# A change to a kernel

A Trainium2 kernel in raw Bass. Each change is traced through the code before it is run; then its result is given, and at the end why.

## The inputs

The reference program's inputs, by name, type and shape:

~~~text
x: float32 [4, 64, 128, 128]
L0_conv_w_qkv: float32 [128, 64]
L0_conv_gamma1: float32 [128]
L0_conv_beta1: float32 [128]
L0_conv_pos_relative: float32 [16, 255]
L0_conv_gate_qr: float32 [1]
L0_conv_gate_kr: float32 [1]
L0_conv_gate_v_pos: float32 [1]
L0_conv_gate_v: float32 [1]
L0_conv_gamma_att: float32 [24]
L0_conv_beta_att: float32 [24]
L0_conv_gamma_v: float32 [16]
L0_conv_beta_v: float32 [16]
L1_conv_weight: float32 [64, 64, 3, 3]
L1_conv_pg_weight: float32 [27, 64, 3, 3]
L1_conv_pg_bias: float32 [27]
L2_conv_weight_loc: float32 [64, 64, 3, 3]
L2_conv_weight_L: float32 [64, 64, 9, 9]
L2_conv_bias_loc: float32 [64]
L2_conv_bias_ro: float32 [64]
L2_conv_eps_w: float32 [64, 64, 9]
L2_conv_eps_b: float32 [64]
L3_conv_W1: float32 [64, 64]
L3_conv_b1: float32 [64]
L3_conv_W2: float32 [576, 64]
L3_conv_b2: float32 [576]
L3_conv_alpha: float32 []
~~~

## The kernel

This version passes the check below. Parts that the changes do not touch are left out, as marked.

~~~python
import concourse.bass as bass
from concourse import mybir
from contextlib import ExitStack
import numpy as np
F32 = mybir.dt.float32
BF16 = mybir.dt.bfloat16
I32 = mybir.dt.int32
ALU = mybir.AluOpType
ACT = mybir.ActivationFunctionType
AX = mybir.AxisListType
B, C, H, W = 4, 64, 128, 128
HW = H * W
HALF = H // 2
HEADS, QK, VD = 8, 4, 8
O2 = 128
KK = 9
STEPS = 5
NSEQ = 8
# ... lines 19 to 23 left out
V_GV, V_BV, V_PGB, V_BLOC, V_BRO, V_EPSB, V_B1, V_B2, V_ALPHA, V_W, V_EPS, NVEC = 12, 14, 16, 17, 18, 19, 20, 21, 30, 31, 32, 33
class Steps:
    def __init__(self, eng, sem, start=0):
        self.eng, self.sem, self.start, self.n = eng, sem, start, 0
    def add(self, ins):
        ins.then_inc(self.sem, 1)
        self.n += 1
# ... lines 31 to 35 left out
class Env:
    def __init__(self, nc, ctx):
        self.nc, self.ctx, self.count, self.of_layer = nc, ctx, 0, []
    def sem(self, name):
        self.count += 1
        self.of_layer.append(self.nc.alloc_semaphore(f"{name}_{self.count}"))
        return self.of_layer[-1]
# ... lines 43 to 49 left out
    def sb(self, name, shape, dt=F32):
        return self.ctx.enter_context(self.nc.sbuf_tensor(name, shape, dt))
def load_constants(env, const_dram):
    nc = env.nc
    loaded = env.loaded = env.ctx.enter_context(nc.semaphore("const_loaded"))
    env.loads = 16 * len(const_dram)
# ... lines 56 to 63 left out
    here, stated, link = env.sem("half_loaded0"), env.sem("half_stated"), env.sem("stats_chain")
# ... lines 65 to 90 left out
def group_norm(env, layer):
    nc = env.nc
    moments, summed, var_ready, rooted, link = (env.sem(n) for n in ("gn_moments", "gn_summed", "gn_var", "gn_root", "gn_chain"))
    with (
        nc.sbuf_tensor(f"gn_t{layer}", [128, 4, B], F32) as t,
        nc.psum_tensor(f"gn_p{layer}", [128, 2 * B], F32) as ps,
# ... lines 97 to 123 left out
def qkv_stats(env, x):
    nc = env.nc
    N = 2048
# ... lines 127 to 129 left out
    normed, projected, rectified, stated, link, rooted = (
        env.sem(n) for n in ("x_normed", "qkv_projected", "qkv_rectified", "qkv_stated", "qkv_chain", "qkv_root"))
    kept = env.sem("stats_kept")
    with (
# ... lines 134 to 138 left out
        nc.psum_tensor("qs_p", [128, 2, N], F32) as ps,
# ... lines 140 to 200 left out
def attention_stats(env, x, posrev, v_dram):
# ... lines 202 to 206 left out
        env.sem(n) for n in ("pos_loaded", "pos_grams", "pos_kept", "bc_made", "bc_kept", "ones_set"))
    staged, projected, evacuated, affine, grammed, used, v_scaled, v_stored, link, plink = (
        env.sem(n) for n in ("group_staged", "group_projected", "group_evacuated", "qk_affine", "grammed", "grams_used",
                             "v_affine", "v_stored", "grams_chain", "v_chain"))
    v_ready = env.sem("v_evacuated")
    v_stored1 = env.sem("v_stored1")
    with ExitStack() as m:
# ... lines 214 to 225 left out
        py = m.enter_context(nc.psum_tensor("as_py", [128, 2, 512], F32))
        pg = m.enter_context(nc.psum_tensor("as_pg", [128, 2, 512], F32))
        pb = m.enter_context(nc.psum_tensor("as_pb", [128, 2, 512], F32))
# ... lines 229 to 271 left out
        def _(act):
            act.wait_ge(ones_set, 4)
            with act.Fori(0, B) as b:
                if True:
                    with act.Fori(0, PER) as i:
                        for s in range(2):
                            u = (b * PER + i) * 2 + s
                            act.wait_ge(grammed, (b * PER + i) * 4)
                            for k in range(2):
                                act.wait_ge(projected, (b * PER + i) * 4 + 2 * s + k + 1)
                                src = py[:, k, :].rearrange("p (n f) -> p n f", n=4)
                                dst = yt[:, s, k, :, :].rearrange("p n (q f) -> p n q f", q=2)[:, :, :, 0:32]
# ... lines 284 to 291 left out
        def _(pe):
# ... lines 293 to 297 left out
            for r in range(8):
# ... lines 299 to 303 left out
                for a in range(8):
                    for j in range(4):
# ... lines 306 to 309 left out
                        last = nc.tensor.matmul(pb[32 * j:32 * j + 32, r % 2, 33 * a + 32:33 * a + 33], w, one[:, :],
                                                start=True, stop=True, tile_position=(0, 32 * j))
                last.then_inc(tables_made, 1)
            with pe.Fori(0, B * PER) as v:
                for s in range(2):
                    for k in range(2):
# ... lines 316 to 319 left out
                        for n in range(4):
                            last = nc.tensor.matmul(py[:, k, 128 * n:128 * n + 128], xw[:, s, k, n, :], env.wqkv[:, :],
                                                    start=True, stop=True)
                        last.then_inc(projected, 1)
                    for k in range(2):
                        pe.wait_ge(affine, v * 4 + 2 * s + k + 1)
                        pe.wait_ge(used, v * 2 + s)
                        for n in range(4):
                            for q in range(2):
                                y = yt[:, s, k, n, 33 * q:33 * q + 33]
                                last = nc.tensor.matmul(pg[32 * n:32 * n + 32, k, 64 * q:64 * q + 33], y[:, 0:32], y,
# ... lines 331 to 391 left out
def attention_scales(env):
    nc = env.nc
    summed, var_ready, rooted, const_ready, const_made, link = (
        env.sem(n) for n in ("mom_summed", "att_var", "att_root", "att_const", "att_const_bc", "att_chain"))
    count = float(B * W * H * H)
    with ExitStack() as m:
        t = m.enter_context(nc.sbuf_tensor("sc_t", [128, 8, 3], F32))
        ps = m.enter_context(nc.psum_tensor("sc_p", [128, 512], F32))
# ... lines 400 to 445 left out
def split_qk(env, x, y1, y2):
    nc = env.nc
    N = 8 * H
    PER = W // 16
    img = [env.sem("image_loaded0"), env.sem("image_loaded1")]
    staged, projected, rectified, scaled, high, rest, middle, low = (
        env.sem(n) for n in ("sp_staged", "sp_projected", "sp_rectified", "sp_scaled", "sp_high", "sp_rest", "sp_middle", "sp_low"))
    stored = [env.sem("parts_stored0"), env.sem("parts_stored1")]
    with ExitStack() as m:
# ... lines 455 to 461 left out
        ps = m.enter_context(nc.psum_tensor("sp_ps", [128, 2, N], F32))
# ... lines 463 to 514 left out
        def _(pe):
            with pe.Fori(0, B * PER) as v:
                for s in range(2):
                    pe.wait_ge(staged, 2 * v + s + 1)
                    pe.wait_ge(rectified, 2 * v)
                    for n in range(2):
                        last = nc.tensor.matmul(ps[:, s, 512 * n:512 * n + 512], env.wqkv[:, :],
# ... lines 522 to 544 left out
def attention(env, posrev, y1, y2, v_dram, av_d, den_d, vp_d):
    nc = env.nc
    N = NSEQ * H
# ... lines 548 to 550 left out
    stored = [env.sem("block_stored0"), env.sem("block_stored1")]
# ... lines 552 to 557 left out
    GROUPS = ((0, 3), (24, 2), (40, 1))
    with ExitStack() as m:
# ... lines 560 to 562 left out
        X = sb("at_x", [128, 2, NH, H])
# ... lines 564 to 577 left out
        rows = lambda y, t0, nt, r0, c: y[t0:t0 + nt, r0:r0 + c * HEADS, :]
        @block.sync
        def _(sp):
# ... lines 581 to 587 left out
            def load(k, s):
                px = bass.ds(k * N, N)
                for g, (r0, nt) in enumerate(GROUPS):
                    sp.dma_start(a[r0:r0 + 8 * nt, s, :, :],
                                 y2[0:nt, :, px].rearrange("t (r h) f -> (t r) h f", h=HEADS)).then_inc(arrived[s], 16)
                    q0 = 64 + r0 // 2
                    sp.dma_start(a[q0:q0 + 4 * nt, s, :, :],
                                 y1[0, 0:nt, :, px].rearrange("t (r h) f -> (t r) h f", h=HEADS)).then_inc(arrived[s], 16)
                    for e in range(nt):
                        sp.dma_start(kb[q0 + 4 * e:q0 + 4 * e + 4, s, :, :],
                                     y1[1, g, :, px].rearrange("(r h) f -> r h f", h=HEADS)).then_inc(arrived[s], 16)
# ... lines 599 to 603 left out
            def store(k, s):
                sp.wait_ge(av_out, 4 * k + 4)
                sp.wait_ge(vp_out, 4 * k + 4)
                for j in range(4):
                    src = o1[32 * j:32 * j + 9, s, :, :]
                    every4 = lambda d: d.rearrange("r (a f) p -> r a f p", f=4)[:, :, j, :]
                    sp.dma_start(every4(av_d[bass.ds(k, 1)].rearrange("o c h n p -> (o c) (h n) p")), src[0:8]
                                 ).then_inc(stored[s], 16)
                    sp.dma_start(every4(den_d[bass.ds(k, 1)].rearrange("o h n p -> o (h n) p")), src[8:9]
                                 ).then_inc(stored[s], 16)
                    sp.dma_start(vp_d[bass.ds(k, 1)].rearrange("o c h n p -> (o c) (h n) p")[:, :, 32 * j:32 * j + 32],
                                 o2[32 * j:32 * j + 8, s, :, :]).then_inc(stored[s], 16)
# ... lines 616 to 644 left out
        def _(pe):
            def qk(k, s, q, ts):
                for t in ts:
# ... lines 648 to 653 left out
                    for e in range(4):
                        nh = 16 * q + 4 * t + e
                        c = slice((nh % NSEQ) * H, (nh % NSEQ) * H + H)
                        last = nc.tensor.matmul(pq[:, t % 2, 128 * e:128 * e + 128], kb[64:88, s, nh // NSEQ, c],
# ... lines 658 to 663 left out
            def transposed(k, s, q, t):
# ... lines 665 to 671 left out
                for e in range(4):
                    nh = 16 * q + 4 * t + e
                    last = nc.tensor.transpose(ptt[:, t % 2, 128 * e:128 * e + 128], X[:, s, nh, :], env.ident[:, :])
# ... lines 675 to 681 left out
            def spread(k, s, q, t):
# ... lines 683 to 688 left out
                for e in range(4):
                    last = nc.tensor.matmul(ptt[:, t % 2, 128 * e:128 * e + 128],
# ... lines 691 to 693 left out
            def times_v(k, s, q, t, prev):
# ... lines 695 to 699 left out
                for j in range(4):
                    nh = 16 * q + 4 * t + j
                    at = ((nh % NSEQ) * HEADS + nh // NSEQ) * 9
                    last = nc.tensor.matmul(pvv[32 * j:32 * j + 9, 0, 128 * t:128 * t + 128], vt[:, s, at:at + 9],
# ... lines 704 to 706 left out
            def times_vpos(k, s, f, prev):
# ... lines 708 to 712 left out
                for i in range(8):
                    for j in range(4):
                        p = 32 * j + 8 * f + i
                        last = nc.tensor.matmul(pvv[32 * j:32 * j + 8, 0, 64 * i:64 * i + 64], pv[:, :, 127 - p],
                                                X[:, s, :, p], start=True, stop=True, tile_position=(0, 32 * j))
                last.then_inc(vp_done, 1)
            def relative(k, s, r):
# ... lines 720 to 724 left out
                for i in range(8):
                    p = 8 * r + i
                    last = nc.tensor.matmul(prr[:, r % 2, 64 * i:64 * i + 64], rel[:, 127 - p:255 - p],
# ... lines 728 to 876 left out
def normalise_attention(env, av_d, den_d, vp_d, zav_d, zvp_d):
    nc = env.nc
    N = 2 * NSEQ * H
    PER = 4
    loaded = [env.sem("nz_loaded0"), env.sem("nz_loaded1")]
    stored = [env.sem("nz_stored0"), env.sem("nz_stored1")]
    den_in, turned, den_out = env.sem("sums_loaded"), env.sem("sums_inverted"), env.sem("sums_stored")
    av_ready, vp_ready, stated, kept, link = (
        env.sem(n) for n in ("nz_av", "nz_vp", "nz_stated", "nz_kept", "nz_chain"))
    summed, var_ready, rooted = env.sem("z_summed"), env.sem("z_var"), env.sem("z_root")
    with ExitStack() as m:
        sb = lambda n, s, d=F32: m.enter_context(nc.sbuf_tensor(n, s, d))
        av, vp, den = sb("nz_av", [128, 2, N]), sb("nz_vp", [128, 2, N]), sb("nz_den", [128, 2, N])
        inv = sb("nz_inv", [128, B, NSEQ * H])
# ... lines 891 to 893 left out
        ps = m.enter_context(nc.psum_tensor("nz_ps", [128, 512], F32))
        block = m.enter_context(nc.Block())
        def load(eng, b, i, s):
            for half in range(2):
                for e in range(2):
                    k = b * 16 + half * 8 + i * 2 + e
                    dst = lambda d: d[64 * half:64 * half + 64, s, e * 1024:e * 1024 + 1024]
                    src = lambda d: d[bass.ds(k, 1)].rearrange("o c h n p -> (o h) c (n p)")
                    eng.dma_start(dst(av), src(av_d)).then_inc(loaded[s], 16)
                    eng.dma_start(dst(vp), src(vp_d)).then_inc(loaded[s], 16)
                    eng.dma_start(dst(den), den_d[bass.ds(k, 1)].rearrange("o h n p -> (o h) (n p)")
                                  .rearrange("h (c f) -> h c f", c=1).broadcast_to([HEADS, VD, NSEQ * H])).then_inc(loaded[s], 16)
# ... lines 906 to 984 left out
def add_attention(env, x, zav_d, zvp_d, x1):
# ... lines 986 to 988 left out
    stored = [env.sem("aa_stored0"), env.sem("aa_stored1")]
    scaled, mixed, summed, stated, aggregated, kept = (
        env.sem(n) for n in ("aa_scaled", "aa_mixed", "aa_summed", "aa_stated", "aa_aggr", "aa_kept"))
    with ExitStack() as m:
# ... lines 993 to 998 left out
        def _(sp):
            def load(b, s):
                for z, d in ((za, zav_d), (zp, zvp_d)):
                    sp.dma_start(z[:, s, :, :], d.rearrange("b s r w p -> b (s r) w p")[bass.ds(b, 1), :, :, P * s:P * s + P]
                                 .rearrange("o r w p -> (o r) w p")).then_inc(loaded[s], 16)
                for half in range(2):
                    sp.dma_start(xs[64 * half:64 * half + 64, s, :, :],
                                 x[bass.ds(b, 1), :, P * s:P * s + P, 64 * half:64 * half + 64].rearrange("o c h w -> (o c) h w")
                                 ).then_inc(loaded[s], 16)
# ... lines 1008 to 1028 left out
        def _(dve):
            with dve.Fori(0, B) as b:
                for s in range(2):
# ... lines 1032 to 1035 left out
                    dve.wait_ge(stored[s], 32 * b)
# ... lines 1037 to 1050 left out
def load_padded(sp, xp, x, b, sem, read=None):
    img = x[bass.ds(b, 1)].rearrange("o c h w -> (o c) h w")
    sp.dma_start(xp[0:64, 1:H + 1, 1:W + 1], img).then_inc(sem, 16)
    sp.dma_start(xp[64:128, 0:H, 1:W + 1], img).then_inc(sem, 16)
# ... lines 1055 to 1063 left out
    for p0, p1, r0, r1 in ((0, 128, 1, H), (0, 64, H, H + 1), (64, 128, 0, 1)):
        v = xp[p0:p1, r0:r1, 1:W + 1]
        c.add(nc.vector.tensor_scalar(v, v, env.gsc[p0:p1, bass.ds(b, 1)], env.gsh[p0:p1, bass.ds(b, 1)], ALU.mult, ALU.add))
def convolve(nc, out, weights, xp, row, steps=None):
    for i in range(6):
        ky, kx = i // 3 * 2, i % 3
        last = nc.tensor.matmul(out, weights[:, i, :], xp[:, bass.ds(row + ky, 4), kx:kx + W], start=(i == 0), stop=(i == 5))
    return last
def deformable(env, x1, pgw, dcw, table, x2):
    nc = env.nc
    G = H // 4
    x_in, wl, cleared, link, normed = (env.sem(n) for n in ("xp_loaded", "dcw_loaded", "borders_cleared", "dc_chain", "xp_normed"))
    xt_done, xt_out, t_stored, z_stored = (env.sem(n) for n in ("xt_done", "xt_out", "table_stored", "table_zeroed"))
    conv_done, conv_out, prt_done, mask_out, idx_ready = (
        env.sem(n) for n in ("offsets_done", "offsets_out", "offsets_turned", "mask_out", "indices_ready"))
# ... lines 1079 to 1081 left out
    st_out, o_done, o_out = (env.sem(n) for n in ("samples_out", "group_done", "group_out"))
    raw_in = [env.sem("raw_loaded0"), env.sem("raw_loaded1")]
# ... lines 1084 to 1086 left out
    with ExitStack() as m:
# ... lines 1088 to 1111 left out
        ps = m.enter_context(nc.psum_tensor("dc_ps", [128, 5, 512], F32))
        block = m.enter_context(nc.Block())
        def pairs(eng, b, params, consume, begin=lambda b: None):
# ... lines 1115 to 1126 left out
        def _(sp):
# ... lines 1128 to 1138 left out
            def begin(b):
                if b:
                    sp.wait_ge(conv_done, b * G)
                sp.dma_start(xp[0:64, 1:H + 1, 1:W + 1], x1[b]).then_inc(x_in, 16)
                sp.dma_start(xp[64:128, 0:H, 1:W + 1], x1[b]).then_inc(x_in, 16)
# ... lines 1144 to 1150 left out
            for b in range(B):
                load_raw = lambda g, s: sp.dma_start(
                    raw[:, s, :], x1.rearrange("b c h w -> b c (h w)")[bass.ds(b, 1), :, bass.ds(g * 512, 512)]
                    .rearrange("o c f -> (o c) f")).then_inc(raw_in[s], 16)
                def params(g, s):
                    load_raw(g, s)
                def consume(g, s):
                    sp.wait_ge(o_out, b * G + g + 1)
# ... lines 1159 to 1182 left out
        def _(act):
# ... lines 1184 to 1192 left out
            for b in range(B):
                def params(g, s):
# ... lines 1195 to 1197 left out
                    nc.scalar.activation(off[0:32, :], pc[:, :], ACT.Identity, bias=env.vecs[0:32, V_PGB:V_PGB + 1]).then_inc(conv_out, 1)
# ... lines 1199 to 1209 left out
        def _(pe):
            pe.wait_ge(wl, 32)
            def begin(b):
                pe.wait_ge(normed, b + 1)
# ... lines 1214 to 1224 left out
            for b in range(B):
# ... lines 1226 to 1235 left out
                def consume(g, s):
# ... lines 1237 to 1245 left out
                    pe.wait_ge(o_out, n)
# ... lines 1247 to 1252 left out
        def _(dve):
# ... lines 1254 to 1270 left out
            def begin(b):
# ... lines 1272 to 1275 left out
                nc.vector.tensor_scalar(base[:, :, :, :], base0[:, :, :, :], 1.0, None, ALU.mult).then_inc(normed, 1)
                dve.wait_ge(normed, b + 1)
                assert c.n == PROLOGUE
            begin(0)
            for b in range(B):
# ... lines 1281 to 1308 left out
                def consume(g, s):
# ... lines 1310 to 1328 left out
                    dve.wait_ge(raw_in[s], (n - s) * 8 + 16)
                    dve.wait_ge(out_st[s], (n - s) * 8)
                    nc.vector.tensor_tensor(xo[:, s, :], po[:, :], raw[:, s, :], ALU.add).then_inc(o_out, 1)
                    dve.wait_ge(o_out, n + 1)
# ... lines 1333 to 1347 left out
def bayes_weights(env, ins, wst, bias):
    nc = env.nc
    loaded, e_ready, e_done, l_done, link = (env.sem(n) for n in ("bw_loaded", "bw_abs", "bw_exp", "bw_ln", "bw_chain"))
    with (
# ... lines 1352 to 1354 left out
        nc.sbuf_tensor("bw_low", [128, KK, KK], F32) as low,
# ... lines 1356 to 1359 left out
    ):
        N = C * KK
        @block.sync
        def _(sp):
            for dst, src in ((L[:, :, :, :], ins["l2_L"]), (loc[:, :, :], ins["l2_loc"]), (eps[:, :, :], ins["l2_eps"]),
                             (low[:, :, :], ins["lower"])):
                sp.dma_start(dst, src).then_inc(loaded, 16)
        @block.scalar
        def _(act):
            act.wait_ge(e_ready, 1)
            nc.scalar.activation(e[:, :], e[:, :], ACT.Exp, scale=-1.0).then_inc(e_done, 1)
# ... lines 1371 to 1405 left out
def convolution(env, ins, x2, x3):
# ... lines 1407 to 1409 left out
    normed, link, conv_done, o_out, stated, kept = (
        env.sem(n) for n in ("cv_x_normed", "cv_chain", "cv_done", "cv_out", "x3_stated", "x3_kept"))
    cleared = env.sem("cv_cleared")
    raw_in = [env.sem("cv_raw_loaded0"), env.sem("cv_raw_loaded1")]
    out_st = [env.sem("x3_stored0"), env.sem("x3_stored1")]
    with ExitStack() as m:
# ... lines 1416 to 1426 left out
        def ahead(eng, load, store):
            load(0, 0)
            with eng.Fori(0, G // 2 - 1) as i:
                load(2 * i + 1, 1)
                store(2 * i, 0)
                load(2 * i + 2, 0)
                store(2 * i + 1, 1)
            load(G - 1, 1)
            store(G - 2, 0)
            store(G - 1, 1)
        @block.sync
        def _(sp):
            def load_image(b):
                sp.wait_ge(cleared, 1)
                sp.dma_start(padded[b % 2][0:64, 1:H + 1, 1:W + 1], x2[b]).then_inc(x_in[b % 2], 16)
                sp.dma_start(padded[b % 2][64:128, 0:H, 1:W + 1], x2[b]).then_inc(x_in[b % 2], 16)
            load_image(0)
            for b in range(B):
# ... lines 1445 to 1448 left out
                def load(g, s):
                    sp.dma_start(raw[:, s, :], flat(x2, b, g)).then_inc(raw_in[s], 16)
                def store(g, s):
                    sp.wait_ge(o_out, b * G + g + 1)
                    sp.dma_start(flat(x3, b, g), xo[:, s, :]).then_inc(out_st[s], 16)
                ahead(sp, load, store)
# ... lines 1455 to 1457 left out
        def _(act):
            act.wait_ge(cleared, 1)
            for b in range(B):
                act.wait_ge(x_in[b % 2], 32 * (b // 2) + 32)
                for p0, p1, r0, r1 in ((0, 128, 1, H), (0, 64, H, H + 1), (64, 128, 0, 1)):
                    v = padded[b % 2][p0:p1, r0:r1, 1:W + 1]
                    nc.scalar.activation(v, v, ACT.Identity, scale=env.gsc[p0:p1, b:b + 1], bias=env.gsh[p0:p1, b:b + 1]
                                         ).then_inc(normed, 1)
        @block.tensor
        def _(pe):
            for b in range(B):
                with pe.Fori(0, G // 2) as i:
                    pe.wait_ge(normed, 3 * b + 3)
                    for s in range(2):
                        pe.wait_ge(o_out, b * G + 2 * i)
                        convolve(nc, po[:, s, :], wst, padded[b % 2], 8 * i + 4 * s).then_inc(conv_done, 1)
        @block.vector
        def _(dve):
            c = Steps(dve, link)
# ... lines 1477 to 1480 left out
            with dve.Fori(0, B) as b:
                with dve.Fori(0, G // 2) as i:
                    for s in range(2):
                        n = b * G + 2 * i + s
                        dve.wait_ge(conv_done, n + 1)
                        dve.wait_ge(raw_in[s], (n - s) * 8 + 16)
                        dve.wait_ge(out_st[s], (n - s) * 8)
                        nc.vector.scalar_tensor_tensor(out=xo[:, s, :], in0=po[:, s, :], scalar=bias[0:64, 0:1], in1=raw[:, s, :],
                                                       op0=ALU.add, op1=ALU.add).then_inc(o_out, 1)
                        dve.wait_ge(kept, n)
                        dve.wait_ge(o_out, n + 1)
                        nc.vector.bn_stats(now[:, s, :], xo[:, s, :]).then_inc(stated, 1)
                        dve.wait_ge(stated, n + 1)
                        nc.vector.tensor_scalar(st[:, :, :].rearrange("p b f -> p (b f)")[:, bass.ds(n * 6, 6)], now[:, s, :],
                                                1.0, None, ALU.mult).then_inc(kept, 1)
            dve.wait_ge(kept, B * G)
            full_moments(env, c, st)
def dynamic_filters(env, ins, x3, out):
# ... lines 1499 to 1505 stand in the diff
    ROWS = CH * R
    UPDATED = (STEPS - 1) * GR
    x_in = [env.sem(f"df_x_loaded{g}") for g in range(GR)]
    copied = [env.sem(f"df_rows_copied{g}") for g in range(GR)]
    w_in, normed, link, raw_in, stored = (env.sem(n) for n in (
        "df_w_loaded", "df_normed", "df_chain", "df_raw_loaded", "df_stored"))
    hidden, active, tapped, product, squared, nadded, sadded = (env.sem(n) for n in (
        "hidden_done", "gelu_done", "tap_done", "product_done", "square_done", "squares_added", "singles_added"))
    ysummed, nsummed, yjoined, njoined = (env.sem(n) for n in (
        "products_summed", "squares_summed", "y_joined", "n_joined"))
    rooted, logged, seeded, checked, scaled, refined, moved, stepout, o_out = (env.sem(n) for n in (
        "norm_done", "norm_logged", "inverse_seeded", "seed_checked", "chunk_scaled", "chunk_refined", "rows_moved",
        "last_step_added", "df_out"))
    negated = env.sem("alpha_negated")
    with ExitStack() as m:
        sb = lambda n, s, d=F32: m.enter_context(nc.sbuf_tensor(n, s, d))
        h = sb("df_h", [128, H + 2, PW])
        w1, wp, ws = sb("df_w1", [128, 128]), sb("df_wp", [128, 3, 128]), sb("df_ws", [128, 3, 128])
        pair = sb("df_pair", [128, 64])
        t = sb("df_t", [128, 2, N])
        inv, alpha = sb("df_inv", [128, CH, N]), sb("df_alpha", [128, 1])
        pr, sq = sb("df_pr", [128, RING, N]), sb("df_sq", [128, RING, N])
        yr, nr = sb("df_y", [128, 2, CH, N]), sb("df_n", [128, 2, CH, N])
        ro, yo = sb("df_raw", [128, CH, N]), sb("df_o", [128, CH, N])
        p1 = m.enter_context(nc.psum_tensor("df_p1", [128, N], F32))
        py = m.enter_context(nc.psum_tensor("df_py", [128, N], F32))
        pn = m.enter_context(nc.psum_tensor("df_pn", [128, N], F32))
        pk = m.enter_context(nc.psum_tensor("df_pk", [128, BANKS, N], F32))
        block = m.enter_context(nc.Block())
        rows = lambda n: n.rearrange("p (r w) -> p r w", w=W)
        top = lambda n: GROUPS[n // CH][2] * ROWS + n % CH * R
        centre = lambda n: h[:, top(n) + 1:top(n) + 1 + R:2, 1:W + 1]
        alternate = lambda x, b, g, s: x[b].rearrange("c (r two) w -> c r two w", two=2)[:, g * ROWS // 2:(g + 1) * ROWS // 2, s, :]
        def shifted(n, k):
            y = top(n) + (k % 2 if k < 6 else 2)
            kx = k // 2 if k < 6 else k - 6
# ... lines 1542 to 1557 stand in the diff
                sp.dma_start(h[64:128, y:y + ROWS:2, 1:W + 1], h[0:64, y + 1:y + 1 + ROWS:2, 1:W + 1]).then_inc(copied[g], 16)
            sp.wait_ge(link, 3)
            for g in range(GR):
                load(0, g)
# ... lines 1562 to 1593 stand in the diff
                    pe.wait_ge(normed, b * GR + g + 1)
                nc.tensor.matmul(p1[:, :], w1[:, :], centre(n), start=True, stop=True).then_inc(hidden, 1)
            def tap(n, k):
                j = KK * n + k
                if k == 0:
                    pe.wait_ge(active, n + 1)
                if j >= BANKS:
                    pe.wait_ge(squared, j - BANKS + 1)
                if k < 6:
                    p = slice(64 * (k % 2), 64 * (k % 2) + 64)
                    nc.tensor.matmul(pk[:, j % BANKS, :], wp[p, k // 2, :], t[p, n % 2, :], start=True, stop=True,
                                     tile_position=(64 * (k % 2), 0)).then_inc(tapped, 1)
                else:
                    nc.tensor.matmul(pk[:, j % BANKS, :], ws[:, k - 6, :], t[:, n % 2, :], start=True, stop=True).then_inc(tapped, 1)
            def sums(n):
                pe.wait_ge(product, KK * n + KK)
                if n:
                    pe.wait_ge(yjoined, n)
                for k in range(6):
                    s = k % 2
                    nc.tensor.matmul(py[64 * s:64 * s + 64, :], pair[:, :], pr[:, (KK * n + k) % RING, :], start=(k < 2), stop=False,
                                     tile_position=(0, 64 * s))
                for s in range(2):
# ... lines 1617 to 1627 stand in the diff
            hid(0)
            for n in range(NC):
                for k in range(6):
                    tap(n, k)
                if n:
                    sums(n - 1)
                if n + 1 < NC:
                    hid(n + 1)
                for k in range(6, KK):
                    tap(n, k)
            sums(NC - 1)
        @block.scalar
        def _(act):
            for dst, src in ((w1[:, :], ins["l3_w1"]), (wp[:, :, :], ins["l3_wp"]), (ws[:, :, :], ins["l3_ws"]), (pair[:, :], ins["pair"])):
                act.dma_start(dst, src).then_inc(w_in, 16)
            def norm(b, g):
                act.wait_ge(x_in[g], 32 * (b + 1))
                v = h[:, g * ROWS + 1:(g + 1) * ROWS + 1:2, 1:W + 1]
                nc.scalar.activation(v, v, ACT.Identity, scale=env.gsc[:, b:b + 1], bias=env.gsh[:, b:b + 1]).then_inc(normed, 1)
            def gelu(n):
# ... lines 1648 to 1650 left out
                nc.scalar.activation(t[:, n % 2, :], p1[:, :], ACT.Gelu, bias=env.vecs[:, V_B1:V_B1 + 1]).then_inc(active, 1)
            def square(n, k):
# ... lines 1653 to 1656 left out
                    act.wait_ge(nsummed, n)
                act.wait_ge(product, j + 1)
                bias = V_B2 + (k // 2 if k < 6 else k - 3)
                nc.scalar.activation(sq[:, j % RING, :], pk[:, j % BANKS, :], ACT.Square, bias=env.vecs[:, bias:bias + 1]
                                     ).then_inc(squared, 1)
            def root(q, i):
                act.wait_ge(njoined, CH * q + 2 * i + 2)
                n = nr[:, q % 2, 2 * i:2 * i + 2, :]
                nc.scalar.activation(n, n, ACT.Sqrt).then_inc(rooted, 1)
# ... lines 1666 to 1673 stand in the diff
                act.wait_ge(logged, 2 * q + i + 1)
                n = inv[:, 2 * i:2 * i + 2, :]
                nc.scalar.activation(n, n, ACT.Exp, scale=-1.0).then_inc(seeded, 1)
            act.wait_ge(env.loaded, env.loads)
            for g in range(GR):
                norm(0, g)
            gelu(0)
            for n in range(NC):
                q, c = n // CH, n % CH
                for k in range(KK):
                    square(n, k)
                    if k == 5 and n + 1 < NC:
# ... lines 1686 to 1692 left out
                    if q >= 2 and (c, k) == (3, 2):
                        b, step, g = GROUPS[q - 2]
                        if step == STEPS - 1 and b + 1 < B:
                            norm(b + 1, g)
            for stage in (root, log, seed):
                for i in range(2):
                    stage(Q - 1, i)
        @block.gpsimd
        def _(pool):
# ... lines 1702 to 1738 stand in the diff
            nc.vector.memset(h[0:64, 0:1, 1:W + 1], 0.0).then_inc(link, 1)
            nc.vector.memset(h[64:128, H:H + 1, 1:W + 1], 0.0).then_inc(link, 1)
            dve.wait_ge(link, 3)
            def join(n):
                q, c = n // CH, n % CH
                dve.wait_ge(ysummed, n + 1)
# ... lines 1745 to 1785 stand in the diff
            for n in range(NC):
                q, c = n // CH, n % CH
                b, step, g = GROUPS[q]
                for k in range(KK):
                    j = KK * n + k
                    if k == 0:
                        dve.wait_ge(copied[g], 32 * (b * STEPS + step + 1))
                        if c == 0 and g:
                            dve.wait_ge(copied[g - 1], 32 * (b * STEPS + step + 1))
                    if k == 6 and c == CH - 1 and g + 1 < GR:
                        dve.wait_ge(copied[g + 1], 32 * (b * STEPS + step + 1))
                    dve.wait_ge(tapped, j + 1)
                    bias = V_B2 + (k // 2 if k < 6 else k - 3)
# ... lines 1799 to 1823 stand in the diff
        env.vecs = env.sb("vecs", [128, NVEC])
        env.mv = env.sb("mv", [128, B, 2])
        env.gsc = env.sb("gsc", [128, B])
        env.gsh = env.sb("gsh", [128, B])
        env.gavg = env.sb("gavg", [128, 128])
        env.ident = env.sb("ident", [128, 128])
        env.headsum = env.sb("headsum", [128, 128])
        env.same_head = env.sb("same_head", [128, 33])
        env.wqkv = env.sb("wqkv", [64, O2])
        env.s1 = env.sb("s1", [128, 1])
        env.t1 = env.sb("t1", [128, 1])
        env.tmp = env.sb("tmp", [128, 16])
        env.mom = env.sb("mom", [128, 3, 2])
        env.hconst = env.sb("hconst", [128, HEADS])
        env.alpha = env.sb("alpha", [64, 2])
        env.ab = env.sb("ab", [64, 4])
        env.vavg = env.sb("vavg", [128, 128])
        env.zc = env.sb("zc", [128, 3])
        env.coef = env.sb("coef", [128, 3])
        load_constants(env, [(env.vecs[:, :], ins["vecs"]), (env.gavg[:, :], ins["gavg"]), (env.ident[:, :], ins["ident"]),
# ... lines 1844 to 1849 left out
        v_dram = nc.dram_tensor("v_t", (B, W // 4, H, 4 * HEADS * 9), F32, kind="Internal").ap()
# ... lines 1851 to 1858 left out
        zav_d = nc.dram_tensor("zav_d", (B, 2, 64, W // 2, H), F32, kind="Internal").ap()
        zvp_d = nc.dram_tensor("zvp_d", (B, 2, 64, W // 2, H), F32, kind="Internal").ap()
        x1 = nc.dram_tensor("x1", (B, C, H, W), F32, kind="Internal").ap()
# ... lines 1862 to 1866 left out
        x2 = nc.dram_tensor("x2", (B, C, H, W), F32, kind="Internal").ap()
# ... lines 1868 to 1870 left out
        x3 = nc.dram_tensor("x3", (B, C, H, W), F32, kind="Internal").ap()
        convolution(env, ins, x2, x3)
        group_norm(env, 3)
        dynamic_filters(env, ins, x3, out)
def layout(i):
# ... lines 1876 to 1879 left out
    vecs = np.zeros((128, NVEC), np.float32)
    vecs[:, V_GAMMA1] = f["L0_conv_gamma1"][order]
    vecs[:, V_BETA1] = f["L0_conv_beta1"][order]
    heads = np.arange(128) % 8
    chead = np.arange(128) % 64 // 8
    for j in range(3):
        vecs[:, V_GATT + j] = f["L0_conv_gamma_att"][8 * j + heads]
        vecs[:, V_BATT + j] = f["L0_conv_beta_att"][8 * j + heads]
    for j in range(2):
        vecs[:, V_GV + j] = f["L0_conv_gamma_v"][8 * j + chead]
        vecs[:, V_BV + j] = f["L0_conv_beta_v"][8 * j + chead]
    for v, n in ((V_GATEQ, "gate_qr"), (V_GATEK, "gate_kr"), (V_GATEV, "gate_v"), (V_GATEVP, "gate_v_pos")):
        vecs[:, v] = f["L0_conv_" + n][0]
    taps = np.array([*range(0, 18, 2), *range(1, 18, 2), *range(18, 27)])
    vecs[:27, V_PGB] = f["L1_conv_pg_bias"][taps]
    vecs[:, V_BLOC] = dup(f["L2_conv_bias_loc"])
    vecs[:, V_BRO] = dup(f["L2_conv_bias_ro"])
    vecs[:, V_EPSB] = dup(f["L2_conv_eps_b"])
    vecs[:, V_B1] = dup(f["L3_conv_b1"])
    tap = lambda k: f["L3_conv_b2"][k::9]
    for kx in range(3):
        vecs[:, V_B2 + kx] = np.concatenate([tap(kx), tap(3 + kx)])
        vecs[:, V_B2 + 3 + kx] = dup(tap(6 + kx))
    vecs[:, V_ALPHA] = f["L3_conv_alpha"]
    vecs[:, V_W] = np.arange(128)
# ... lines 1905 to 1955 left out
~~~

## The check

Each version is built for the chip and then run in the instruction-level simulator with its race detector on. The run must end, and the outputs must be finite and agree with the reference within bounds. A version can fail by a data race, a semaphore race, a deadlock, NaN or inf, wrong values, a read of memory that it has not written, or a refusal by the build. The simulator fills memory that was never written with NaN and refuses most reads of bytes that still belong to an earlier tile.

## Change 1, to the kernel above

~~~diff
--- before.py
+++ after.py
@@ -1499,7 +1499,7 @@
     nc = env.nc
     CH, GR, R = 4, 4, 8
     N = R // 2 * W
-    BANKS, RING = 5, 15
+    BANKS, RING, LAG, ADDS = 5, 15, 6, 4
     GROUPS = [(b, step, g) for b in range(B) for step in range(STEPS) for g in range(GR)]
     Q = len(GROUPS)
     NC = Q * CH
@@ -1542,16 +1542,28 @@
             return h[:, y:y + R:2, kx:kx + W]
         def updates(b, step, g):
             return b * UPDATED + (step - 1) * GR + g + 1
+        def wait_update(eng, n):
+            b, step, g = GROUPS[n // CH]
+            if step < STEPS - 1:
+                eng.wait_ge(moved, CH * updates(b, step + 1, g) - CH + n % CH + 1)
+            else:
+                eng.wait_ge(stepout, CH * (b * GR + g) + n % CH + 1)
         @block.sync
         def _(sp):
             def load(b, g):
                 for s in range(2):
                     sp.dma_start(h[64 * s:64 * s + 64, g * ROWS + 1:(g + 1) * ROWS + 1:2, 1:W + 1], alternate(x3, b, g, s)
                                  ).then_inc(x_in[g], 16)
-            def load_raw(b, g):
-                for s in range(2):
-                    sp.dma_start(ro[64 * s:64 * s + 64, :, :].rearrange("p c (r w) -> p (c r) w", w=W), alternate(x3, b, g, s)
-                                 ).then_inc(raw_in, 16)
+            def piece(x, o):
+                b, g, i = o // (CH * GR), o // CH % GR, o % CH
+                return [(alternate(x, b, g, s)[:, R // 2 * i:R // 2 * i + R // 2, :], slice(64 * s, 64 * s + 64)) for s in range(2)]
+            def load_raw(o):
+                for src, p in piece(x3, o):
+                    sp.dma_start(rows(ro[p, o % CH, :]), src).then_inc(raw_in, 16)
+            def store(o):
+                sp.wait_ge(o_out, o + 1)
+                for dst, p in piece(out, o):
+                    sp.dma_start(dst, rows(yo[p, o % CH, :])).then_inc(stored, 16)
             def copy(g):
                 y = g * ROWS
                 sp.dma_start(h[0:64, y + 2:y + 2 + ROWS:2, 1:W + 1], h[64:128, y + 1:y + 1 + ROWS:2, 1:W + 1]).then_inc(copied[g], 16)
@@ -1562,32 +1574,36 @@
             for g in range(GR):
                 sp.wait_ge(normed, g + 1)
                 copy(g)
+            for o in range(CH):
+                load_raw(o)
             for b, step, g in GROUPS:
-                if step == STEPS - 2 and g == 0:
-                    load_raw(b, 0)
                 if step < STEPS - 1:
                     sp.wait_ge(moved, CH * updates(b, step + 1, g))
                     copy(g)
-                else:
+                    continue
+                for i in range(CH):
+                    o = CH * (b * GR + g) + i
+                    store(o)
+                    if o + CH < CH * B * GR:
+                        load_raw(o + CH)
+                    if i == 1 and g and b + 1 < B:
+                        sp.wait_ge(normed, (b + 1) * GR + g)
+                        copy(g - 1)
+                if b + 1 < B:
                     sp.wait_ge(stepout, CH * (b * GR + g + 1))
-                    if b + 1 < B:
-                        load(b + 1, g)
-                    sp.wait_ge(o_out, CH * (b * GR + g + 1))
-                    for s in range(2):
-                        sp.dma_start(alternate(out, b, g, s), yo[64 * s:64 * s + 64, :, :].rearrange("p c (r w) -> p (c r) w", w=W)
-                                     ).then_inc(stored, 16)
-                    if g + 1 < GR:
-                        load_raw(b, g + 1)
-                    if b + 1 < B:
-                        sp.wait_ge(normed, (b + 1) * GR + g + 1)
+                    load(b + 1, g)
+                    if g == GR - 1:
+                        sp.wait_ge(normed, (b + 2) * GR)
                         copy(g)
-            sp.wait_ge(stored, 32 * B * GR)
+            sp.wait_ge(stored, 32 * CH * B * GR)
         @block.tensor
         def _(pe):
             def hid(n):
                 b, step, g = GROUPS[n // CH]
                 if n:
                     pe.wait_ge(active, n)
+                if n >= LAG + 1:
+                    wait_update(pe, n - LAG - 1)
                 if step:
                     pe.wait_ge(moved, CH * updates(b, step, g))
                 else:
@@ -1617,11 +1633,14 @@
                     last = nc.tensor.matmul(py[64 * s:64 * s + 64, :], env.ident[:, 64 * s:64 * s + 64],
                                             pr[:, (KK * n + 8) % RING, :], start=False, stop=True, tile_position=(0, 64 * s))
                 last.then_inc(ysummed, 1)
-                pe.wait_ge(nadded, 6 * n + 4)
+                pe.wait_ge(squared, KK * n + 6)
                 if n:
                     pe.wait_ge(njoined, n)
-                for s in range(2):
-                    last = nc.tensor.matmul(pn[64 * s:64 * s + 64, :], pair[:, :], sq[:, (KK * n + s) % RING, :], start=True, stop=True,
+                for k in (4, 5, 0, 1):
+                    s = k % 2
+                    if k == 0:
+                        pe.wait_ge(nadded, ADDS * n + 2)
+                    last = nc.tensor.matmul(pn[64 * s:64 * s + 64, :], pair[:, :], sq[:, (KK * n + k) % RING, :], start=(k >= 4), stop=(k < 4),
                                             tile_position=(0, 64 * s))
                 last.then_inc(nsummed, 1)
             pe.wait_ge(w_in, 64)
@@ -1666,8 +1685,8 @@
             def log(q, i):
                 act.wait_ge(rooted, 2 * q + i + 1)
                 if q:
+                    act.wait_ge(checked, CH * (q - 1) + 2 * i + 2)
                     act.wait_ge(scaled, CH * (q - 1) + 2 * i + 2)
-                    act.wait_ge(checked, CH * (q - 1) + 2 * i + 2)
                 nc.scalar.activation(inv[:, 2 * i:2 * i + 2, :], nr[:, q % 2, 2 * i:2 * i + 2, :], ACT.Ln,
                                      bias=env.vecs[:, V_EPS:V_EPS + 1]).then_inc(logged, 1)
             def seed(q, i):
@@ -1702,37 +1721,29 @@
             def add(n, into, other, earlier=0):
                 pool.wait_ge(squared, KK * n + other + 1)
                 if earlier:
-                    pool.wait_ge(nadded, 6 * n + earlier)
+                    pool.wait_ge(nadded, ADDS * n + earlier)
                 a = sq[:, (KK * n + into) % RING, :]
                 nc.gpsimd.tensor_tensor(a, a, sq[:, (KK * n + other) % RING, :], ALU.add).then_inc(nadded, 1)
             def singles(n):
                 pool.wait_ge(product, KK * n + 8)
                 a = pr[:, (KK * n + 6) % RING, :]
                 nc.gpsimd.tensor_tensor(a, a, pr[:, (KK * n + 7) % RING, :], ALU.add).then_inc(sadded, 1)
-            def scale(q, i):
+            def scale(n):
+                q, i = n // CH, n % CH
                 pool.wait_ge(seeded, 2 * q + i // 2 + 1)
-                pool.wait_ge(yjoined, CH * q + i + 1)
+                pool.wait_ge(yjoined, n + 1)
                 y = yr[:, q % 2, i, :]
                 nc.gpsimd.tensor_tensor(y, y, inv[:, i, :], ALU.mult).then_inc(scaled, 1)
             for n in range(NC):
-                q, c = n // CH, n % CH
                 add(n, 0, 2)
                 add(n, 1, 3)
-                if q and c == 2:
-                    scale(q - 1, 1)
-                add(n, 0, 4, 1)
-                add(n, 1, 5, 2)
-                if q and c == 2:
-                    scale(q - 1, 2)
+                if n >= LAG - 1:
+                    scale(n - LAG + 1)
                 singles(n)
                 add(n, 6, 7)
-                if q and c == 2:
-                    scale(q - 1, 3)
-                add(n, 6, 8, 5)
-                if q and c == 1:
-                    scale(q - 1, 0)
-            for i in range(CH):
-                scale(Q - 1, i)
+                add(n, 6, 8, 3)
+            for n in range(NC - LAG + 1, NC):
+                scale(n)
         @block.vector
         def _(dve):
             nc.vector.memset(h[:, :, 0:PW:PW - 1], 0.0).then_inc(link, 1)
@@ -1745,41 +1756,40 @@
                 dve.wait_ge(sadded, n + 1)
                 nc.vector.tensor_tensor(yr[:, q % 2, c, :], py[:, :], pr[:, (KK * n + 6) % RING, :], ALU.add).then_inc(yjoined, 1)
                 dve.wait_ge(nsummed, n + 1)
-                dve.wait_ge(nadded, 6 * n + 6)
+                dve.wait_ge(nadded, ADDS * n + ADDS)
                 nc.vector.tensor_tensor(nr[:, q % 2, c, :], pn[:, :], sq[:, (KK * n + 6) % RING, :], ALU.add).then_inc(njoined, 1)
-            def check(q, i):
-                n = nr[:, q % 2, i, :]
+            def check(n):
+                q, i = n // CH, n % CH
                 dve.wait_ge(seeded, 2 * q + i // 2 + 1)
-                nc.vector.scalar_tensor_tensor(out=n, in0=n, scalar=env.vecs[:, V_EPS:V_EPS + 1], in1=inv[:, i, :],
+                dve.wait_ge(active, min(n + LAG + 1, NC))
+                if n:
+                    wait_update(dve, n - 1)
+                nc.vector.scalar_tensor_tensor(out=p1[:, :], in0=nr[:, q % 2, i, :], scalar=env.vecs[:, V_EPS:V_EPS + 1], in1=inv[:, i, :],
                                                op0=ALU.add, op1=ALU.mult).then_inc(checked, 1)
-            def refine(q, i):
-                y = yr[:, q % 2, i, :]
-                dve.wait_ge(checked, CH * q + i + 1)
-                dve.wait_ge(scaled, CH * q + i + 1)
-                nc.vector.scalar_tensor_tensor(out=y, in0=nr[:, q % 2, i, :], scalar=-2.0, in1=y, op0=ALU.add, op1=ALU.mult
-                                               ).then_inc(refined, 1)
-            def update(q, i):
-                b, step, g = GROUPS[q]
-                n = CH * q + i
+            def refine(n):
+                dve.wait_ge(checked, n + 1)
+                dve.wait_ge(scaled, n + 1)
+                nc.vector.scalar_tensor_tensor(out=p1[:, :], in0=p1[:, :], scalar=-2.0, in1=yr[:, n // CH % 2, n % CH, :],
+                                               op0=ALU.add, op1=ALU.mult).then_inc(refined, 1)
+            def update(n):
+                b, step, g = GROUPS[n // CH]
                 dve.wait_ge(refined, n + 1)
-                y = rows(yr[:, q % 2, i, :])
                 if step < STEPS - 1:
-                    nc.vector.scalar_tensor_tensor(out=centre(n), in0=y, scalar=alpha[:, 0:1], in1=centre(n), op0=ALU.mult, op1=ALU.add
-                                                   ).then_inc(moved, 1)
+                    nc.vector.scalar_tensor_tensor(out=centre(n), in0=rows(p1[:, :]), scalar=alpha[:, 0:1], in1=centre(n),
+                                                   op0=ALU.mult, op1=ALU.add).then_inc(moved, 1)
                 else:
-                    o = CH * (b * GR + g) + i
+                    o = CH * (b * GR + g) + n % CH
                     if o >= CH:
-                        dve.wait_ge(stored, 32 * (o // CH))
-                    nc.vector.scalar_tensor_tensor(out=rows(yo[:, i, :]), in0=y, scalar=alpha[:, 0:1], in1=centre(n), op0=ALU.mult, op1=ALU.add
-                                                   ).then_inc(stepout, 1)
-            def residual(q, i):
-                b, step, g = GROUPS[q]
-                o = CH * (b * GR + g) + i
-                dve.wait_ge(raw_in, 32 * (o // CH + 1))
-                dve.wait_ge(stepout, o + 1)
-                nc.vector.tensor_tensor(yo[:, i, :], yo[:, i, :], ro[:, i, :], ALU.add).then_inc(o_out, 1)
-            CHECK = {(1, 6): 0, (1, 8): 1, (2, 1): 2, (2, 3): 3}
-            REFINE = {(2, 5): 0, (2, 7): 1, (3, 1): 2, (3, 3): 3}
+                        dve.wait_ge(stored, 32 * (o - CH + 1))
+                    nc.vector.scalar_tensor_tensor(out=rows(yo[:, o % CH, :]), in0=rows(p1[:, :]), scalar=alpha[:, 0:1], in1=centre(n),
+                                                   op0=ALU.mult, op1=ALU.add).then_inc(stepout, 1)
+            def residual(n):
+                b, step, g = GROUPS[n // CH]
+                if step == STEPS - 1:
+                    o = CH * (b * GR + g) + n % CH
+                    dve.wait_ge(raw_in, 32 * (o + 1))
+                    dve.wait_ge(stepout, o + 1)
+                    nc.vector.tensor_tensor(yo[:, o % CH, :], yo[:, o % CH, :], ro[:, o % CH, :], ALU.add).then_inc(o_out, 1)
             dve.wait_ge(env.loaded, env.loads)
             nc.vector.tensor_scalar(alpha[:, :], env.vecs[:, V_ALPHA:V_ALPHA + 1], -1.0, None, ALU.mult).then_inc(negated, 1)
             dve.wait_ge(negated, 1)
@@ -1799,25 +1809,14 @@
                     nc.vector.scalar_tensor_tensor(out=rows(pr[:, j % RING, :]), in0=rows(pk[:, j % BANKS, :]),
                                                    scalar=env.vecs[:, bias:bias + 1], in1=shifted(n, k), op0=ALU.add, op1=ALU.mult
                                                    ).then_inc(product, 1)
-                    if q >= 2 and c == 0 and k < CH:
-                        update(q - 2, k)
-                    if q >= 2 and c == 0 and 4 <= k < 4 + CH and GROUPS[q - 2][1] == STEPS - 1:
-                        residual(q - 2, k - 4)
+                    if n >= LAG and k < 4:
+                        (check, refine, update, residual)[k](n - LAG)
                     if k == 5 and n:
                         join(n - 1)
-                    if q and (c, k) in CHECK:
-                        check(q - 1, CHECK[c, k])
-                    if q and (c, k) in REFINE:
-                        refine(q - 1, REFINE[c, k])
             join(NC - 1)
-            for i in range(CH):
-                check(Q - 1, i)
-                refine(Q - 1, i)
-            for q in (Q - 2, Q - 1):
-                for i in range(CH):
-                    update(q, i)
-                for i in range(CH):
-                    residual(q, i)
+            for n in range(NC - LAG, NC):
+                for stage in (check, refine, update, residual):
+                    stage(n)
 def program(nc, ins, out):
     with ExitStack() as ctx:
         env = Env(nc, ctx)
~~~

### Trace

1. The hunks in diff order.
 - Constants: `LAG` = 6 and `ADDS` = 4 join `BANKS` = 5 and `RING` = 15.
 - Helper and SP: `wait_update` reads `moved`/`stepout`. `load_raw` and `store` now work per chunk on `ro`/`yo` slot `o % CH`, with `raw_in`/`stored` counted 32 per chunk.
 - SP loop: four early raw loads, stores per chunk, and `copy(g - 1)` moved to `i == 1` of the next group.
 - `hid`: one more wait, on an update.
 - `sums`: `pn` accumulates `sq` 4, 5, 0, 1 and waits `squared` and `nadded`.
 - `log`: two waits swapped.
 - Pool: four adds per chunk and one `scale` per chunk.
 - DVE helpers: check, refine and update go through bank `p1` at lag 6.
 - DVE loop: the four stages run at k = 0..3, with a tail of 6 chunks.

2. Sizes. N = 512, Q = 80, NC = 320. PSUM is `p1`, `py`, `pn` and 5 banks of `pk`, 8 in all and unchanged. No SBUF tensor grows.

3. Does bank `p1` have two users at once? `check(m)` runs in DVE chunk n = m+6 and waits `active` for `min(n + 1, NC)`, so `gelu(n)` has finished reading. `hid(n+1)` waits `wait_update(pe, n - 6)`, which is the update of that same m. At n = 6: check(0) waits `active` 7 and hid(7) waits update(0). At n = 319: check(313) waits `active` 320. In the tail, check(314) waits 320 and update(313). ACT, DVE and PE take turns. Closed.

4. Are the counts in `wait_update` right? For (b, step, g) below step 4, `updates(b, step+1, g)` = 16b+4·step+g+1, so the value is 4·(16b+4·step+g)+i+1, the number of `moved` increments up to that chunk. At step 4 it is 4(4b+g)+i+1 on `stepout`. Both match.

5. Can `hid(n+1)` deadlock with DVE? It stands after taps 0..5 of n and `sums(n-1)`. The update is at DVE (n, 2), which needs taps 0..2 of n, already issued. `sums(n-1)` needs products of n-1 and `njoined` n-1, given by join(n-2) at DVE (n-1, 5). No cycle.

6. Operands. The new check has two SBUF inputs starting at partition 0 and output in PSUM, fp32. Refine has `p1` as its only PSUM input, as does update. The Trainium skill's PSUM page allows one PSUM tensor input and 4-byte writes. Legal.

7. `pn` accumulation. k = 4 (s 0) and k = 5 (s 1) have start=True on partitions 0-63 and 64-127. k = 0 and 1 then add. The two groups write different quadrants, so neither clears the other's bits. The sums 4+(0+2) and 5+(1+3) are the old ones. `squared` 9n+6 covers squares 0..5, and `nadded` 4n+2 covers both adds. Join waits 4n+4, both adds into slot 6; `add(n, 6, 8, 3)` waits for the third. Counts agree.

8. PE now reads `sq` 4 and 5 of chunk n. Square (n+2, 1) and (n+2, 2) reuse those ring slots. The printed `act.wait_ge(nsummed, n)` covers them if it was met during chunk n+1, but its condition is in left-out lines. The remainder rests there.

9. `pr` reuse. Product (n, 6..8) overwrites slots 0..2 of n-1, after join(n-1) at k = 5 waited `ysummed` n. Closed.

10. `inv`. `log(q, 1)` needs check(4(q-1)+3), at DVE chunk 4(q+1)+1, k = 0. `root(q, 1)` itself needs join(4q+3) at DVE chunk 4(q+1), k = 5. The ACT placement is left out. If log stands at c ≥ 1, gelu for that chunk is already issued and the check can run. Scale for the same chunk runs in pool chunk 4(q+1). No cycle is visible in the printed lines.

11. `yr`/`nr` reuse. join(m) overwrites data of m-8 in DVE chunk m+1. Check and refine of m-8 ran in chunk m-2, with `checked`, `scaled` and `refined` waited. Closed.

12. Halo copies and the image change. With q' the group index of (b, 4, g), stepout completes at DVE 4q'+9 and norm(b+1, g) sits at ACT (4q'+11, k 2). `copy(g)` follows at `i == 1` of group g+1, about 4q'+11, and is needed at 4q'+15 or 4q'+16. For g = 3 the wait `(b + 2) * GR` equals the norm of (b+1, 3). `copied[g]` still gets 5 copies of 32 per image. Centre rows are odd indices read only by their own group, so `load(b+1, g)` after stepout is safe. Closed.

13. `raw_in`. SP runs `for o in range(CH): load_raw(o)`. Each call issues two DMAs of +16 on `raw_in`, so 8 DMAs with total 128 are issued with no wait between them. The first `residual` (o = 0, DVE chunk 70, k 3) has `dve.wait_ge(raw_in, 32 * (o + 1))` = 32, then reads `ro[:, 0, :]`. Must the first 32 counts come from load 0? The Trainium skill's DMA page states that completion is not FIFO per issuing engine, and that a semaphore shared by DMAs in flight can reach a count through a later DMA's partial increments. Nothing on SP waits between the loads. Loads 1, 2 and 3 can therefore meet the wait of 32. The elapsed 70 chunks make stale data unlikely but give no ordering.

14. Did the replaced code have this? It waited `32 * (o // CH + 1)`, with one two-DMA batch outstanding. The next `load_raw(b, g + 1)` followed `o_out` of the whole group, so each wait asked for every increment issued. The per-chunk version loses that exactness. Nearby code uses one semaphore per slot: `raw_in[s]`, `out_st[s]`, `copied[g]`, `x_in[g]`.

15. `stored`. `update` waits `stored` ≥ 32(o-3) before it writes `yo[o % 4]`. At o = 4 the wait is 32, yet residuals 0..3 are done, so SP may have issued stores 0, 1, 2 and 3, up to 128. Store 1's increments can stand in for a missing part of store 0, which still reads `yo` slot 0. It is the same fault, with a data hazard behind it. In the steady state, `load_raw(o+4)` is likewise issued while earlier loads may be in flight.

16. Does another wait repair either? `o_out` proves that DVE finished the residual, not that a store landed. SP waits for `stored` only at the end, 32·64 = 2048, an exact total. Neither is repaired.

17. Weighing: arithmetic, `p1` hand-over, halo order and operand rules hold as far as printed. The mixed increments on `raw_in` exist on every schedule from the first four loads and are met at the first residual; `stored` follows at o = 4. A race detector should report a wait that different DMA increments can meet. The forecast is a semaphore race, first on `raw_in`.

Verdict before the run: it fails with a semaphore race (chance of passing: 9 in 100).

### Result

The version failed with a semaphore race.

~~~text
SemaphoreRace: DVE (I-43219) waits for semaphore $141 df_stored_191 >= 32, which can be met by SP (I-14231) (incremented it to 16), SP (I-14232) (incremented it to 32) and also by SP (I-14246) (incremented it to 112), SP (I-14247) (incremented it to 128): on hardware the wait may pass after either.
~~~

## Trying a fix

Step 15 found it: at o = 4 `update` waits for `stored` >= 32, meant for store 0 (16, 32), while store 3 (112, 128) is unordered with it. Each slot needs its own `stored`; `raw_in` from step 13 has the same slip and gets the same split.

~~~diff
--- before.py
+++ after.py
@@ -1508,6 +1508,7 @@
     x_in = [env.sem(f"df_x_loaded{g}") for g in range(GR)]
     copied = [env.sem(f"df_rows_copied{g}") for g in range(GR)]
-    w_in, normed, link, raw_in, stored = (env.sem(n) for n in (
-        "df_w_loaded", "df_normed", "df_chain", "df_raw_loaded", "df_stored"))
+    raw_in = [env.sem(f"df_raw_loaded{i}") for i in range(CH)]
+    stored = [env.sem(f"df_stored{i}") for i in range(CH)]
+    w_in, normed, link = (env.sem(n) for n in ("df_w_loaded", "df_normed", "df_chain"))
     hidden, active, tapped, product, squared, nadded, sadded = (env.sem(n) for n in (
         "hidden_done", "gelu_done", "tap_done", "product_done", "square_done", "squares_added", "singles_added"))
@@ -1560,9 +1561,9 @@
             def load_raw(o):
                 for src, p in piece(x3, o):
-                    sp.dma_start(rows(ro[p, o % CH, :]), src).then_inc(raw_in, 16)
+                    sp.dma_start(rows(ro[p, o % CH, :]), src).then_inc(raw_in[o % CH], 16)
             def store(o):
                 sp.wait_ge(o_out, o + 1)
                 for dst, p in piece(out, o):
-                    sp.dma_start(dst, rows(yo[p, o % CH, :])).then_inc(stored, 16)
+                    sp.dma_start(dst, rows(yo[p, o % CH, :])).then_inc(stored[o % CH], 16)
             def copy(g):
                 y = g * ROWS
@@ -1596,5 +1597,6 @@
                         sp.wait_ge(normed, (b + 2) * GR)
                         copy(g)
-            sp.wait_ge(stored, 32 * CH * B * GR)
+            for i in range(CH):
+                sp.wait_ge(stored[i], 32 * B * GR)
         @block.tensor
         def _(pe):
@@ -1781,5 +1783,5 @@
                     o = CH * (b * GR + g) + n % CH
                     if o >= CH:
-                        dve.wait_ge(stored, 32 * (o - CH + 1))
+                        dve.wait_ge(stored[o % CH], 32 * (o // CH))
                     nc.vector.scalar_tensor_tensor(out=rows(yo[:, o % CH, :]), in0=rows(p1[:, :]), scalar=alpha[:, 0:1], in1=centre(n),
                                                    op0=ALU.mult, op1=ALU.add).then_inc(stepout, 1)
@@ -1788,5 +1790,5 @@
                 if step == STEPS - 1:
                     o = CH * (b * GR + g) + n % CH
-                    dve.wait_ge(raw_in, 32 * (o + 1))
+                    dve.wait_ge(raw_in[o % CH], 32 * (o // CH + 1))
                     dve.wait_ge(stepout, o + 1)
                     nc.vector.tensor_tensor(yo[:, o % CH, :], yo[:, o % CH, :], ro[:, o % CH, :], ALU.add).then_inc(o_out, 1)
~~~

Store o + 4 follows `o_out` of o + 4, hence the wait for store o; load o + 4 follows `o_out` of o, hence the wait for load o. Each wait then counts every increment issued on its slot. The final waits are 32 * 16 = 512 per slot. Six more semaphores are needed, likely available. The left-out ACT lines, on which the `sq` reuse of step 8 rests, could hide a second fault, but a pass is likelier. Chance of passing: 83 in 100.

The patched version passed the check.

The run confirms that the patched version has no reported race and ends with right values; it was not run on a chip. The patch cures the fault: each slot's wait now counts every increment issued on it. Chunk transfers and their overlap stay; the price is six more semaphores. The `raw_in` half was not tested alone, so the run does not prove that the check needed it. No further printed place calls for mending.

## Why change 1 failed

The deciding rule is on the Trainium skill's DMA page: completion is not FIFO per issuing engine, and DMAs in flight that share a semaphore can fill each other's count.

The original kernel issued one two-DMA store batch per group. The next batch needed every update of its group, each behind the `stored` wait, so that wait counted every increment issued.

On a chip, update 4 could overwrite `yo` while store 0 still reads it; not run.

The trace in hindsight. The forecast of a semaphore race was right. Step 15 reached the reported wait. Steps 13 to 15 also point at `raw_in`, where the same fault is real from o = 4: the wait for 160 can be met by increments of loads 5 to 7. The message does not name it, and the patched version removes it with `raw_in[o % CH]`.

False is step 17's "first on `raw_in`": the reported semaphore is `df_stored_191`. The first `raw_in` residual wait, in DVE chunk 70, does precede the `stored` wait in chunk 74, but the checker reported the latter.

Steps 13, 16 and 17 also miss an order at that first `raw_in` wait. SP issues halo copies after the first four loads, and DVE waits for them on `copied[g]` before chunk 70. By the same DMA page, a semaphore increment lands only after every earlier write from its DMA engine, and a DMA over 64 partitions and 64 channels, as both the loads and the copies are, uses all 16 engines. Loads 0 to 3 have therefore landed before residual 0 on a chip.

Steps 8 and 10 rested partly on left-out ACT lines. Those lines are the same in the patched version, which passed, so the result raises nothing against them.

To carry over. When a change splits one batch of DMAs per semaphore wait into several chunk transfers, check whether a later chunk can be issued before the wait for an earlier one is met. If so, an increment that is ordered neither after the wait nor after the increments that the wait counts can meet it early. One cure is a semaphore for each buffer slot, with the slot's next transfer ordered after the wait for its last one; another is to order the later transfer behind the earlier one's completion. Recount every wait, the final one included.
